# A change to a kernel

A Trainium2 kernel in raw Bass. Each change is traced through the code before it is run; then its result is given, and at the end why.

## The inputs

The reference program's inputs, by name, type and shape:

~~~text
x: float32 [4, 512, 512]
ctx_1024: float32 [4, 512, 256]
L0_xattn_in_proj_w: float32 [512, 256]
L0_xattn_conv_w: float32 [512, 1, 4]
L0_xattn_conv_b: float32 [512]
L0_xattn_x_proj_w: float32 [48, 512]
L0_xattn_dt_proj_w: float32 [512, 16]
L0_xattn_dt_proj_b: float32 [512]
L0_xattn_A_log: float32 [512, 16]
L0_xattn_D: float32 [512]
L0_ffn_gate_w: float32 [16, 512]
L0_ffn_sgate_w: float32 [1, 512]
L0_ffn_w13: float32 [16, 704, 512]
L0_ffn_w2: float32 [16, 512, 352]
L0_ffn_shared_gate_up_w: float32 [2816, 512]
L0_ffn_shared_down_w: float32 [512, 1408]
L1_xattn_in_proj_w: float32 [512, 256]
L1_xattn_conv_w: float32 [512, 4]
L1_xattn_conv_b: float32 [512]
L1_xattn_x_proj_w: float32 [48, 512]
L1_xattn_dt_proj_w: float32 [512, 16]
L1_xattn_dt_proj_b: float32 [512]
L1_xattn_A_log: float32 [512, 16]
L1_xattn_D: float32 [512]
L1_ffn_w_gate: float32 [2048, 512]
L1_ffn_w_up: float32 [2048, 512]
L1_ffn_w_down: float32 [512, 2048]
~~~

## The kernel

This version passes the check below. Parts that the changes do not touch are left out, as marked.

~~~python
import concourse.bass as bass
from concourse import mybir
from contextlib import ExitStack
F32 = mybir.dt.float32
F16 = mybir.dt.float16
BF16 = mybir.dt.bfloat16
I32 = mybir.dt.int32
U32 = mybir.dt.uint32
ALU = mybir.AluOpType
ACT = mybir.ActivationFunctionType
AX = mybir.AxisListType
ds = bass.ds
P = 128
B, L, H = 4, 512, 512
T = B * L
TT = T // P
DM = 256
DI, NS, DC, DR = 512, 16, 4, 16
KC = DI // P
HC = KC // 2
HK = H // P
E, TOPK, IE = 16, 4, 352
ISH = 1408
NSH = ISH // IE
CSH = ISH // P
TS = 256
NTS = T // TS
NU = NTS * CSH
# ... lines 29 to 32 left out
WE = 4 * 2 * IE + 3 * H
WC = HK * 2 * P + H
NEX = E + NSH
WS = 256.0
XS = 256.0
HS = 16.0
R = 4
WR = 3
IF = 2048
FC = IF // 512
FK = IF // P
STEPS = 2 * NS
EPS = 1e-5
ROUND = 12582912.0
ICH = [(0, 128), (128, 128), (256, 96)]
SHIFT = 2
# ... lines 49 to 51 left out
    first, end, out = (c - 2 * NSH) * P, IE - 2 * P, []
    at = first
# ... lines 54 to 60 left out
class Mem:
    def __init__(self, nc, ctx, tag):
        self.nc, self.ctx, self.tag, self.sems = nc, ctx, tag, []
    def sb(self, name, shape, dt=F32):
        return self.ctx.enter_context(self.nc.sbuf_tensor(f"{self.tag}_{name}", shape, dt))
    def ps(self, name, shape, dt=F32):
        return self.ctx.enter_context(self.nc.psum_tensor(f"{self.tag}_{name}", shape, dt))
    def sem(self, name):
        self.sems.append(self.ctx.enter_context(self.nc.semaphore(f"{self.tag}_{name}")))
        return self.sems[-1]
    def clear(self):
        with self.nc.Block() as block:
            @block.sync
            def _(sp):
                for s in self.sems:
                    sp.sem_clear(s)
class Ssm:
# ... lines 78 to 83 left out
        self.w_in = m.sb("w_in", [P, 2, DI])
        self.w_x = m.sb("w_x", [P, KC, 96 + DR])
        self.w_up = m.sb("w_up", [P, DI])
# ... lines 87 to 92 left out
        self.ident = m.sb("ident", [P, P])
# ... lines 94 to 100 left out
        self.hs = m.sb("hs", [P, R, HC, L])
# ... lines 102 to 115 left out
        self.loaded = m.sem("loaded")
# ... lines 117 to 131 left out
        self.q_rdy = m.sem("q_rdy")
        self.ln_rdy = m.sem("ln_rdy")
# ... lines 134 to 159 left out
        for dst, src in [(self.ident[:], d["ident"]), (self.sel[:], d["sel"][:, 0:NS if self.alone else 2 * NS, :]),
                         (self.w_in[:], d[f"w_in{l}"].rearrange("(k p) n -> p k n", p=P)),
                         (self.w_x[:], d[f"w_x{l}"].rearrange("(k p) n -> p k n", p=P)),
                         (self.w_up[96:96 + DR, :], d[f"w_up{l}"]),
                         (self.cw[:], d[f"cw{l}"].rearrange("(k p) n -> p k n", p=P)),
                         (self.cb[:], d[f"cb{l}"]), (self.db[:], d[f"db{l}"]), (self.Dv[:], d[f"D{l}"]),
# ... lines 166 to 231 left out
    def pe_sum(self, pe, s, j, last=False):
# ... lines 233 to 275 left out
        own = self.acc[:, h * HC:(h + 1) * HC, :]
        self.nc.scalar.activation(own, own, ACT.Exp, scale=-1.0).then_inc(self.e_rdy, 1)
    def act_ln(self, act, b, h):
        act.wait_ge(self.q_rdy, 2 * b + h + 1)
        own = self.tmp[:, h * HC:(h + 1) * HC, :]
        self.nc.scalar.activation(own, own, ACT.Ln, bias=1.0).then_inc(self.ln_rdy, 1)
# ... lines 282 to 299 left out
    def dve_start(self, dve):
        nc = self.nc
        dve.wait_ge(self.loaded, 160)
        for c in range(KC if self.alone else 0):
            nc.vector.tensor_scalar(self.diagD[:, c, :], self.ident[:], self.Dv[:, c:c + 1], None,
                                    ALU.mult).then_inc(self.diag_rdy, 1)
        nc.vector.memset(self.dA[:, :, :, 0:1], 0.0).then_inc(self.diag_rdy, 1)
        dve.sem_inc(self.bu_done, 1)
        dve.sem_inc(self.scan_done, self.ring)
# ... lines 309 to 318 left out
        V, q, part, rest, ps = self.nc.vector, 5 * b, self.bc3[:, b % self.dbl, :], self.low[64:96, :], self.bank_x()
# ... lines 320 to 329 left out
        V, e, t = self.nc.vector, self.acc[:, h * HC:(h + 1) * HC, :], self.tmp[:, h * HC:(h + 1) * HC, :]
# ... lines 331 to 335 left out
        V, own = self.nc.vector, slice(h * HC, (h + 1) * HC)
# ... lines 337 to 343 left out
        V, own = self.nc.vector, slice(h * HC, (h + 1) * HC)
# ... lines 345 to 368 left out
    def pool_y_init(self, pool, b):
        U = self.U[:, b % self.dbl, :, :]
# ... lines 371 to 375 left out
        Y = self.U[:, b % self.dbl, half * HC:(half + 1) * HC, :]
# ... lines 377 to 404 left out
        w_in = [m.sem(f"w_in{i}") for i in range(2)]
# ... lines 406 to 577 left out
            def _(pool):
                def low(j):
                    pool.wait_ge(ws_rdy, j + 1)
                    if j >= 2:
                        pool.wait_ge(w_out[j % 2], 32 * (j // 2))
                    nc.gpsimd.tensor_tensor(wlo[:, j % 2, :], wst[:, j % 2, :], whi[:, j % 2, :],
                                            ALU.subtract).then_inc(lo_rdy, 1)
                S.pool_start(pool)
                for at in EARLY:
                    low(chunk(-1, at))
                for s in range(NST):
                    b, _, _, at = place(s)
                    S.pool_step(pool, s, s % R)
                    if chunk(b, at) is not None:
                        low(chunk(b, at))
# ... lines 593 to 596 left out
        ident = m.sb("ident", [P, P])
        Y = m.sb("Y", [P, TT, L])
        xT = m.sb("xT", [P, 4, HK, P])
        st = m.sb("st", [P, 2, TT, 6])
        mv = m.sb("mv", [P, TT, 2])
        sd = m.sb("sd", [P, 2, TT])
        rstd = m.sb("rstd", [P, 2, TT])
        nmr = m.sb("nmr", [P, 2, TT])
        eps = m.sb("eps", [P, 1])
        G = m.sb("G", [P, TT, L])
        xn = m.sb("xn", [P, 4, H])
# ... lines 608 to 611 left out
        loaded = m.sem("loaded")
        y_in = [m.sem(f"y_in{i}") for i in range(B)]
        eps_rdy = m.sem("eps_rdy")
        st_rdy = m.sem("st_rdy")
        mv_rdy = m.sem("mv_rdy")
        sd_rdy = m.sem("sd_rdy")
        rs_rdy = m.sem("rs_rdy")
        ln_rdy = m.sem("ln_rdy")
        g_rdy = m.sem("g_rdy")
        yg_rdy = m.sem("yg_rdy")
        tr_rdy = m.sem("tr_rdy")
        x_rdy = m.sem("x_rdy")
        xn_rdy = m.sem("xn_rdy")
# ... lines 625 to 631 left out
            def _(sp):
                sp.dma_start(ident[:], d["ident"]).then_inc(loaded, 16)
                if l == 0:
                    sp.dma_start(wr[:], d["w_router"].rearrange("(k p) n -> p k n", p=P)).then_inc(loaded, 16)
                    for i in range(TT):
                        sp.wait_ge(xn_rdy, i + 1)
                        sp.dma_start(r["xn_d"][i * P:(i + 1) * P, :], xn[:, i % 4, :]).then_inc(xn_out[i % 4], 16)
                    for q in range(4):
                        sp.wait_ge(xn_out[q], 16 * TT // 4)
# ... lines 641 to 673 left out
                    nc.vector.scalar_tensor_tensor(out=nmr[:, 1, own], in0=r["mv"][:, own, 0], scalar=-1.0,
                                                   in1=rstd[:, 1, own], op0=ALU.mult, op1=ALU.mult).then_inc(ln_rdy, 1)
# ... lines 676 to 723 left out
            def _(pool):
                for i in range(TT):
                    pool.wait_ge(y_in[i // KC], 16)
                    pool.wait_ge(g_rdy, i + 1)
                    nc.gpsimd.tensor_tensor(Y[:, i, :], Y[:, i, :], G[:, i, :], ALU.mult).then_inc(yg_rdy, 1)
# ... lines 729 to 731 left out
                def y_transpose(b):
                    pe.wait_ge(yg_rdy, (b + 1) * KC)
                    for t in range(KC):
                        i = b * KC + t
                        if i >= 4:
                            pe.wait_ge(x_rdy, i - 3)
                        for c in range(KC):
                            tr = nc.tensor.transpose(pt[i % 4][:, c, :], Y[:, b * KC + c, t * P:(t + 1) * P], ident[:])
                        tr.then_inc(tr_rdy, 1)
# ... lines 741 to 764 left out
def routing(nc, d, r):
    with ExitStack() as ctx:
        m = Mem(nc, ctx, "rt")
        tri = m.sb("tri", [P, P])
        ones = m.sb("ones", [P, P])
# ... lines 770 to 789 left out
        pos = m.sb("pos", [P, TT, TOPK])
# ... lines 791 to 803 left out
        loaded = m.sem("loaded")
# ... lines 805 to 812 left out
        with nc.Block() as block:
# ... lines 814 to 830 left out
            def _(act):
                act.wait_ge(mx_rdy, 1)
                nc.scalar.activation(ex[:], ex[:], ACT.Exp).then_inc(e_rdy, 1)
                nc.scalar.activation(r["sig"][:], r["logit"][:, :, E], ACT.Sigmoid).then_inc(fin, 1)
            @block.vector
            def _(dve):
                n = [0]
                def own(ins):
                    ins.then_inc(step, 1)
                    n[0] += 1
                    dve.wait_ge(step, n[0])
# ... lines 842 to 885 left out
                V.tensor_copy(r["pos"][:], pos[:])
# ... lines 887 to 902 left out
                V.tensor_copy(r["first"][:], start[0:1, :])
# ... lines 904 to 906 left out
                dve.wait_ge(oh_used, TT * TOPK)
                own(V.tensor_copy(r["idx"][:], pi[:]))
            @block.tensor
            def _(pe):
                pe.wait_ge(loaded, 112)
                pe.wait_ge(m_rdy, 1)
                Mf = M[:].rearrange("p t e -> p (t e)")
                nc.tensor.matmul(pr_[:], tri[:], Mf, start=True, stop=True).then_inc(rk_rdy, 1)
                nc.tensor.matmul(pc[:], ones[:], Mf, start=True, stop=True).then_inc(rk_rdy, 1)
                G = TT * TOPK
                for g in range(G):
                    pe.wait_ge(oh_rdy, g + 1)
# ... lines 919 to 924 stand in the diff
        S = Ssm(nc, m, 1, d, dbl=1, ring=2, alone=False)
        ident = S.ident
        Wreg = r["Wreg"]
# ... lines 928 to 931 left out
        xtl = m.sb("xtl", [P, 2, HK, P], F16)
        hth = m.sb("hth", [P, 3, P], F16)
# ... lines 934 to 945 stand in the diff
        pg, pu, py = pgu[0][:, 0:IE], pgu[1][:, 0:IE], pys[0]
        ph = pys[1][:, 0:3 * P].rearrange("p (q n) -> p q n", q=3)
        w_in = m.sem("w_in")
# ... lines 949 to 959 left out
        s_dn = m.sem("s_dn")
        s_y = m.sem("s_y")
        xg_in = [m.sem(f"xg_in{i}") for i in range(2)]
        tx_rdy = m.sem("tx_rdy")
        xh_rdy = m.sem("xh_rdy")
        xl_rdy = m.sem("xl_rdy")
# ... lines 966 to 989 left out
        with nc.Block() as block:
# ... lines 991 to 1011 left out
            def _(pool):
                S.pool_start(pool)
                def fetch(g):
                    nc.gpsimd.indirect_dma_start(
                        out=xg[:, g % 2, :], out_offset=None, in_=r["xn_d"],
                        in_offset=bass.IndirectOffsetOnAxis(ap=r["idx"][:, g:g + 1], axis=0)).then_inc(xg_in[g % 2], 16)
                for slot in range(NU + NSTEP):
                    g = slot - NU
                    if g == -4:
                        pool.wait_ge(sx_tr, TT)
                        fetch(0)
                        fetch(1)
# ... lines 1024 to 1029 stand in the diff
                    s, half, n = step(b, at)
                    if at == PRO:
                        S.pool_y_init(pool, b)
                    else:
                        S.pool_add(pool, b, 1 - half, s - 1, (s - 1) % R)
                    S.pool_step(pool, s, s % R)
                    if at == PER - 1:
                        S.pool_add(pool, b, half, s, s % R)
            @block.tensor
            def _(pe):
# ... lines 1040 to 1094 left out
                def up(g, w, n, between):
                    pe.wait_ge(xl_rdy, g + 1)
                    pe.wait_ge(w_rdy, n)
                    for k in range(HK):
                        if k == 2:
                            between()
                        for xt, z in ((xth, 0), (xth, 1), (xtl, 0)):
                            for ps, o in ((pg, 0), (pu, IE)):
                                mm = nc.tensor.matmul(ps, xt[:, g % 2, k, :], w_of(w, z, P, k * 2 * IE + o, IE),
                                                      start=(k == 0 and z == 0 and xt is xth), stop=(k == HK - 1 and xt is xtl))
                    mm.then_inc(gu_rdy, 1)
# ... lines 1106 to 1109 left out
                for slot in range(NU + NSTEP):
# ... lines 1111 to 1124 left out
                    if g >= 0:
# ... lines 1126 to 1133 left out
                        if g >= 1:
# ... lines 1135 to 1140 stand in the diff
                        S.pe_in(pe, b, at)
# ... lines 1142 to 1161 left out
            def _(act):
# ... lines 1163 to 1200 left out
                for slot in range(NU + NSTEP):
# ... lines 1202 to 1242 left out
                        S.act_u(act, b)
# ... lines 1244 to 1249 stand in the diff
                    y_store(g)
                S.store_y(act, y_ssm, B - 1)
# ... lines 1252 to 1254 left out
            def _(dve):
                def sx_low(i):
# ... lines 1257 to 1259 left out
                    nc.vector.scalar_tensor_tensor(out=xsl[:, t % 2, :, own], in0=px[:], scalar=XS, in1=xsh[:, t % 2, :, own],
                                                   op0=ALU.mult, op1=ALU.subtract).then_inc(sx_lo, 1)
# ... lines 1262 to 1279 left out
                def x_lo(g):
                    dve.wait_ge(xh_rdy, g + 1)
                    nc.vector.scalar_tensor_tensor(out=xtl[:, g % 2, :, :], in0=px[:], scalar=XS, in1=xth[:, g % 2, :, :],
                                                   op0=ALU.mult, op1=ALU.subtract).then_inc(xl_rdy, 1)
# ... lines 1284 to 1288 left out
                def silu_up(g):
                    dve.wait_ge(sg_rdy, g + 1)
                    nc.vector.scalar_tensor_tensor(out=sg, in0=sg, scalar=1.0, in1=pg,
                                                   op0=ALU.add, op1=ALU.mult).then_inc(gt_rdy, 1)
                    dve.wait_ge(gt_rdy, g + 1)
                    nc.vector.scalar_tensor_tensor(out=hh, in0=pu, scalar=0.5 * HS / (XS * WS) ** 2, in1=sg,
# ... lines 1295 to 1300 stand in the diff
                for slot in range(NU + NSTEP):
                    g = slot - NU
# ... lines 1303 to 1319 left out
                    if g == 0:
# ... lines 1321 to 1330 stand in the diff
                        S.dve_split(dve, b)
                    if at in (7, 8):
                        S.dve_t(dve, b, at - 7)
                    if at in (8, 9):
                        S.dve_delta(dve, b, at - 8)
# ... lines 1336 to 1448 stand in the diff
        sx = m.sb("sx", [P, TT, 5])
        hm = m.sb("hm", [P, 2, FC])
        rnd = m.sb("rnd", [P, 1])
# ... lines 1452 to 1455 left out
        pg = [m.ps(f"pg{i}", [P, 512]) for i in range(2)]
# ... lines 1457 to 1466 stand in the diff
        xs_rdy = m.sem("xs_rdy")
        xr_rdy = m.sem("xr_rdy")
        xq_rdy = m.sem("xq_rdy")
        tx_rdy = m.sem("tx_rdy")
# ... lines 1471 to 1476 left out
        rnd_rdy = m.sem("rnd_rdy")
        hq_rdy = m.sem("hq_rdy")
        th_rdy = m.sem("th_rdy")
        hqT_rdy = m.sem("hqT_rdy")
# ... lines 1481 to 1494 stand in the diff
                n = [0]
                def own(ins):
# ... lines 1497 to 1508 stand in the diff
                    own(V.tensor_reduce(s[:, 0:1], xn[:, i % 2, :], AX.X, ALU.max, apply_absolute_value=True))
# ... lines 1510 to 1512 left out
                    V.reciprocal(s[:, 2:3], s[:, 1:2]).then_inc(xs_rdy, 1)
                def add(i):
# ... lines 1515 to 1523 stand in the diff
                        dve.wait_ge(sg_rdy, g + 1)
                        V.scalar_tensor_tensor(out=own_f, in0=pu[g % 2][:], scalar=sx[:, i, 4:5], in1=own_f,
                                               op0=ALU.mult, op1=ALU.mult).then_inc(gh_rdy, 1)
# ... lines 1527 to 1532 stand in the diff
                    own(V.tensor_scalar(s[:, 1:2], s[:, 0:1], 1.0 / 127.0, EPS, ALU.mult, ALU.add))
                    V.tensor_scalar(s[:, 3:4], s[:, 1:2], wsc[:, 2:3], None, ALU.mult)
                    V.reciprocal(s[:, 2:3], s[:, 1:2]).then_inc(s_rdy, 1)
# ... lines 1536 to 1539 left out
                    for a in range(2):
                        half = slice(a * IF // 2, (a + 1) * IF // 2)
                        dve.wait_ge(rnd_rdy, 2 * i + a + 1)
                        V.tensor_scalar(hq[:, i % 2, half], gg[:, i % 2, half], -ROUND, 127.0, ALU.add,
                                        ALU.min).then_inc(hq_rdy, 1)
                    if i:
                        add(i - 1)
# ... lines 1547 to 1560 stand in the diff
                    act.wait_ge(xs_rdy, i + 1)
                    nc.scalar.activation(xi, xi, ACT.Identity, bias=rnd[:], scale=sx[:, i, 2:3]).then_inc(xr_rdy, 1)
                def x_evac(i):
                    act.wait_ge(tx_rdy, i + 1)
                    nc.scalar.copy(xqT[:, i % 2, :, :], pt[0][:, 0:HK, :]).then_inc(xqT_rdy, 1)
                def h_evac(i, a):
# ... lines 1567 to 1579 stand in the diff
                        nc.scalar.activation(gg[:, i % 2, f * 512:(f + 1) * 512], pg[g % 2][:], ACT.Silu,
                                             scale=sx[:, i, 3:4]).then_inc(sg_rdy, 1)
                        if f == 0 and i + 1 < TT:
# ... lines 1583 to 1589 stand in the diff
                    act.wait_ge(s_rdy, i + 1)
                    for a in range(2):
                        half = gg[:, i % 2, a * IF // 2:(a + 1) * IF // 2]
# ... lines 1593 to 1609 stand in the diff
                        pe.wait_ge(hqT_rdy, 2 * (i - 2) + 1)
                    for k in range(HK):
                        tr = nc.tensor.transpose(pt[0][:, k, :], xq[:, i % 2, k * P:(k + 1) * P], ident[:])
                    tr.then_inc(tx_rdy, 1)
                def h_transpose(i, a):
# ... lines 1615 to 1619 left out
                    for k in range(8):
                        o = (8 * a + k) * P
                        tr = nc.tensor.transpose(pt[a][:, k, :], hq[:, i % 2, o:o + P], ident[:])
                    tr.then_inc(th_rdy, 1)
# ... lines 1624 to 1637 stand in the diff
                        if g >= 2:
                            pe.wait_ge(gh_rdy, g - 1)
                        for ps, w in ((pg, 0), (pu, 1)):
                            for k in range(HK):
                                mm = nc.tensor.matmul(ps[g % 2][:], xqT[:, i % 2, k, :], Wq[w][:, k, f * 512:(f + 1) * 512],
                                                      start=(k == 0), stop=(k == HK - 1))
# ... lines 1644 to 1649 stand in the diff
                        down(i - 1)
# ... lines 1651 to 1653 left out
def bass_program(nc, d, out):
# ... lines 1655 to 1658 left out
    y_ssm = nc.dram_tensor("y_ssm", (T, L), F32).ap()
    with ExitStack() as ctx:
        m = Mem(nc, ctx, "all")
        X = m.sb("X", [P, TT, H])
        ssm_first(nc, d, X, y_ssm)
# ... lines 1664 to 1669 stand in the diff
            "w8": m.sb("w8", [P, TT, 8]),
            "pos": m.sb("pos", [P, TT, TOPK], U32),
            "idx": m.sb("idx", [P, NSTEP], U32),
            "tab": m.sb("tab", [1, 2, NSTEP], I32),
            "first": m.sb("first", [1, E], I32),
# ... lines 1675 to 1677 left out
        with nc.sbuf_tensor("all_Wreg", [P, 2 * CSH * WC], F16) as Wreg:
# ... lines 1679 to 1689 stand in the diff
    c = np.ascontiguousarray
# ... lines 1691 to 1734 left out
        up = w13[e].reshape(2 * IE, HK, P).transpose(2, 1, 0)
# ... lines 1736 to 1752 left out
~~~

## The check

Each version is built for the chip and then run in the instruction-level simulator with its race detector on. The run must end, and the outputs must be finite and agree with the reference within bounds. A version can fail by a data race, a semaphore race, a deadlock, NaN or inf, wrong values, a read of memory that it has not written, or a refusal by the build. The simulator fills memory that was never written with NaN and refuses most reads of bytes that still belong to an earlier tile.

## Change 1, to the kernel above

~~~diff
--- before.py
+++ after.py
@@ -919,6 +919,96 @@
                     nc.tensor.matmul(pi[:], ohp[:, g % 4, :], ohs[:, g % 4, :], start=(g == 0),
                                      stop=(g == G - 1)).then_inc(oh_used, 1)
         m.clear()
+class Ternary:
+    N = 24
+    ABS, TOTAL, ROUNDS = 3, 36, 40
+    LEAD = 3
+    def __init__(self, nc, m, d, r, xs, rest, hs, px_of):
+        self.nc, self.r, self.px_of = nc, r, px_of
+        self.src = [d[n].rearrange("(k p) (h n) -> p k h n", p=P, h=2) for n in ("w_gate", "w_up")]
+        self.src.append(d["w_down"].rearrange("(g h k p) n -> p g h k n", h=2, k=2, p=P))
+        self.W = [xs[:, 0, :], xs[:, 1, :]] + [rest[:, i * IF:(i + 1) * IF].bitcast(F32) for i in range(2)]
+        flat = hs[:].rearrange("p a b c -> p (a b c)")
+        self.q = flat[:, 0:IF // 2].bitcast(BF16)
+        self.ones = m.sb("tones", [P, P])
+        self.sum = m.sb("tsum", [P, 3, 8])
+        self.tot = m.sb("ttot", [P, 3])
+        self.inv = m.sb("tinv", [P, 3])
+        self.rnd = m.sb("trnd", [P, 2])
+        self.w_in = [m.sem(f"tw_in{i}") for i in range(4)]
+        self.set_rdy = m.sem("tset_rdy")
+        self.abs_rdy = m.sem("tabs_rdy")
+        self.tot_rdy = m.sem("ttot_rdy")
+        self.all_rdy = m.sem("tall_rdy")
+        self.sc_rdy = m.sem("tsc_rdy")
+        self.up_rdy = m.sem("tup_rdy")
+        self.clip_rdy = m.sem("tclip_rdy")
+        self.q_rdy = m.sem("tq_rdy")
+        self.q_out = m.sem("tq_out")
+    def job(self, g):
+        for z, first, num, den in ((0, self.ABS, 3, 4), (1, self.ROUNDS, 2, 3)):
+            n = g - first
+            if n >= 0 and (n == 0 or n * num // den > (n - 1) * num // den) and n * num // den < self.N:
+                return z, n * num // den
+        return None
+    def act_load(self, act, j):
+        n, w = j % self.N, self.W[j % 4]
+        if j >= 4:
+            last = j - 4
+            if last < self.N:
+                act.wait_ge(self.abs_rdy, last + 1)
+            else:
+                act.wait_ge(self.q_rdy, last - self.N + 1)
+        z, k, h = n // 8, n % 8 // 2, n % 2
+        if z == 2:
+            w = w.rearrange("p (k n) -> p k n", k=2)
+        act.dma_start(w, self.src[z][:, k, h]).then_inc(self.w_in[j % 4], 16)
+    def act_abs(self, act, j):
+        act.wait_ge(self.w_in[j % 4], 16 * (j // 4 + 1))
+        if j:
+            act.wait_ge(self.abs_rdy, j)
+        self.nc.scalar.activation(self.q, self.W[j % 4], ACT.Abs,
+                                  accum_out=self.sum[:, j // 8, j % 8:j % 8 + 1]).then_inc(self.abs_rdy, 1)
+    def act_up(self, act, n):
+        j = self.N + n
+        act.wait_ge(self.w_in[j % 4], 16 * (j // 4 + 1))
+        if n == 0:
+            act.wait_ge(self.sc_rdy, 2)
+        w = self.W[j % 4]
+        self.nc.scalar.activation(w, w, ACT.Identity, bias=self.rnd[:, 0:1],
+                                  scale=self.inv[:, n // 8:n // 8 + 1]).then_inc(self.up_rdy, 1)
+    def pool_clip(self, pool, n):
+        w = self.W[(self.N + n) % 4]
+        pool.wait_ge(self.up_rdy, n + 1)
+        self.nc.gpsimd.tensor_scalar(w, w, ROUND + 1.0, ROUND - 1.0, ALU.min, ALU.max).then_inc(self.clip_rdy, 1)
+    def act_out(self, act, n):
+        act.wait_ge(self.clip_rdy, n + 1)
+        if n:
+            act.wait_ge(self.q_out, 16 * n)
+        self.nc.scalar.activation(self.q, self.W[(self.N + n) % 4], ACT.Identity,
+                                  bias=self.rnd[:, 1:2]).then_inc(self.q_rdy, 1)
+    def act_store(self, act, n):
+        z, k, h = n // 8, n % 8 // 2, n % 2
+        act.wait_ge(self.q_rdy, n + 1)
+        act.dma_start(self.r["wq_d"][z][:, k, h * IF // 2:(h + 1) * IF // 2], self.q).then_inc(self.q_out, 16)
+    def dve_start(self, dve):
+        self.nc.vector.memset(self.ones[:], 1.0).then_inc(self.set_rdy, 1)
+        self.nc.vector.memset(self.rnd[:, 0:1], ROUND).then_inc(self.set_rdy, 1)
+        self.nc.vector.memset(self.rnd[:, 1:2], -ROUND).then_inc(self.set_rdy, 1)
+    def dve_total(self, dve):
+        dve.wait_ge(self.abs_rdy, self.N)
+        self.nc.vector.reduce_sum(self.tot[:], self.sum[:], AX.X).then_inc(self.tot_rdy, 1)
+    def pe_total(self, pe):
+        pe.wait_ge(self.tot_rdy, 1)
+        pe.wait_ge(self.set_rdy, 3)
+        self.nc.tensor.matmul(self.px_of()[:, 0, 0:3], self.ones[:], self.tot[:], start=True, stop=True).then_inc(self.all_rdy, 1)
+        pe.wait_ge(self.sc_rdy, 1)
+    def dve_scale(self, dve):
+        V, wsc = self.nc.vector, self.r["wsc"]
+        dve.wait_ge(self.all_rdy, 1)
+        V.tensor_scalar(wsc[:], self.px_of()[:, 0, 0:3], 1.0 / (H * IF), EPS, ALU.mult, ALU.add).then_inc(self.sc_rdy, 1)
+        dve.wait_ge(self.sc_rdy, 1)
+        V.reciprocal(self.inv[:], wsc[:]).then_inc(self.sc_rdy, 1)
 def experts_and_ssm(nc, d, r, X, y_ssm):
     with ExitStack() as ctx:
         m = Mem(nc, ctx, "moe")
@@ -934,12 +1024,13 @@
         htl = m.sb("htl", [P, 3, P], F16)
         yo = m.sb("yo", [P, 2, H])
         sigs = m.sb("sigs", [P, TT])
-        xsh = m.sb("xsh", [P, 2, HK, TS], F16)
-        xsl = m.sb("xsl", [P, 2, HK, TS], F16)
+        xs_ = m.sb("xsp", [P, 2, 2 * HK * TS // 2])
+        xsh, xsl = [xs_[:, z, :].bitcast(F16).rearrange("p (t k n) -> p t k n", t=2, k=HK) for z in range(2)]
         sgs = m.sb("sgs", [P, 2, IE])
         sg, hh = sgs[:, 0, :], sgs[:, 1, :]
-        hsh = m.sb("hsh", [P, 3, TS], F16)
-        hsl = m.sb("hsl", [P, 3, TS], F16)
+        hs_ = m.sb("hsp", [P, 2, 3, TS], F16)
+        hsh, hsl = hs_[:, 0, :, :], hs_[:, 1, :, :]
+        Q = Ternary(nc, m, d, r, xs_, Wreg[:, WR * 2 * WE:], hs_, px_of=lambda: px)
         pgu = [m.ps(f"pgu{i}", [P, 512]) for i in range(2)]
         pys = [m.ps(f"pys{i}", [P, H]) for i in range(2)]
         px = m.ps("px", [P, HK, P])
@@ -1024,6 +1115,8 @@
                     if 0 <= g < NSTEP - 2:
                         pool.wait_ge(tx_rdy, g + 1)
                         fetch(g + 2)
+                    if g >= 0 and Q.job(g) and Q.job(g)[0] == 1:
+                        Q.pool_clip(pool, Q.job(g)[1])
                     b, at = entry(slot)
                     if at is None or at < PRO:
                         continue
@@ -1135,6 +1228,9 @@
                             h_transpose(g - 1)
                     else:
                         spread_b()
+                    if g == Q.TOTAL:
+                        pe.wait_ge(xl_rdy, g + 1)
+                        Q.pe_total(pe)
                     if -1 <= g < NSTEP - 1:
                         x_transpose(g + 1)
                     if at is not None and at < KC:
@@ -1244,6 +1340,24 @@
                     if at in (6, 7):
                         for c in range(2):
                             S.act_z(act, b, 2 * (at - 6) + c)
+                    if g == 1:
+                        act.wait_ge(s_dn, NU)
+                        for j in range(Q.LEAD):
+                            Q.act_load(act, j)
+                    job = Q.job(g) if g >= 0 else None
+                    if g >= 2 and Q.job(g - 2) and Q.job(g - 2)[0] == 1:
+                        Q.act_store(act, Q.job(g - 2)[1])
+                    if g >= 1 and Q.job(g - 1) and Q.job(g - 1)[0] == 1:
+                        Q.act_out(act, Q.job(g - 1)[1])
+                    if job:
+                        z, j = job
+                        if z == 0:
+                            Q.act_abs(act, j)
+                        else:
+                            Q.act_up(act, j)
+                    if job and z * Q.N + j + Q.LEAD < 2 * Q.N:
+                        Q.act_load(act, z * Q.N + j + Q.LEAD)
+                act.wait_ge(Q.q_out, 16 * Q.N)
                 h_hi(NSTEP - 1)
                 for g in range(NSTEP - 2, NSTEP):
                     y_evac(g)
@@ -1295,6 +1409,7 @@
                                                    op0=ALU.mult, op1=ALU.mult).then_inc(hh_rdy, 1)
                 nc.vector.tensor_scalar(sigs[:], r["sig"][:], 1.0 / (HS * WS), None, ALU.mult).then_inc(sg_scl, 1)
                 S.dve_start(dve)
+                Q.dve_start(dve)
                 dve.wait_ge(sg_scl, 1)
                 sx_low(0)
                 sx_low(1)
@@ -1321,10 +1436,14 @@
                         sh_y(NTS - 1)
                     if g >= 1:
                         h_lo(g - 1)
+                    if g == Q.TOTAL:
+                        Q.dve_scale(dve)
                     if -1 <= g < NSTEP - 1:
                         x_lo(g + 1)
                     if g >= 0:
                         silu_up(g)
+                    if g == Q.TOTAL - 1:
+                        Q.dve_total(dve)
                     if at is not None and at < KC:
                         S.dve_conv(dve, b, at)
                     if at == 6:
@@ -1336,113 +1455,24 @@
                         S.dve_du(dve, b, at - 8)
                 h_lo(NSTEP - 1)
         m.clear()
-def combine(nc, d, r, X, Wq, wsc):
-    with ExitStack() as ctx:
-        m = Mem(nc, ctx, "comb")
-        NR = 8
-        NP = 3 * 4
-        yr = m.sb("yr", [P, NR, H])
-        W = m.sb("W", [P, NP, IF])
-        ones = m.sb("ones", [P, P])
-        wsum = m.sb("wsum", [P, 3, 4])
-        wtot = m.sb("wtot", [P, 3])
-        inv = m.sb("inv", [P, 3])
-        rnd = m.sb("rnd", [P, 2])
-        pa = m.ps("pa", [P, 4])
-        got = [m.sem(f"got{i}") for i in range(NR)]
-        used = m.sem("used")
-        w_in = [m.sem(f"w_in{i}") for i in range(NP)]
-        ones_in = m.sem("ones_in")
-        abs_rdy = m.sem("abs_rdy")
-        tot_rdy = m.sem("tot_rdy")
-        all_rdy = m.sem("all_rdy")
-        sc_rdy = m.sem("sc_rdy")
-        rnd_rdy = m.sem("rnd_rdy")
-        up_rdy = m.sem("up_rdy")
-        clip_rdy = m.sem("clip_rdy")
-        wq_rdy = m.sem("wq_rdy")
-        src = [d[n].rearrange("(k p) n -> k p n", p=P)[k] for n in ("w_gate", "w_up") for k in range(4)]
-        src += [d["w_down"].rearrange("(g k p) n -> g p k n", k=4, p=P)[k] for k in range(4)]
-        with nc.Block() as block:
-            @block.sync
-            def _(sp):
-                sp.dma_start(ones[:], d["ones"]).then_inc(ones_in, 16)
-                for n in range(NP):
-                    dst = W[:, n, :] if n < 8 else W[:, n, :].rearrange("p (k n) -> p k n", k=4)
-                    sp.dma_start(dst, src[n]).then_inc(w_in[n], 16)
-            @block.gpsimd
-            def _(pool):
-                for g in range(TT * TOPK):
-                    i, k = g // TOPK, g % TOPK
-                    if g >= NR:
-                        pool.wait_ge(used, g - NR + 1)
-                    nc.gpsimd.indirect_dma_start(
-                        out=yr[:, g % NR, :], out_offset=None, in_=r["y_d"],
-                        in_offset=bass.IndirectOffsetOnAxis(ap=r["pos"][:, i, k:k + 1], axis=0)).then_inc(got[g % NR], 16)
-            @block.tensor
-            def _(pe):
-                pe.wait_ge(ones_in, 16)
-                pe.wait_ge(tot_rdy, 1)
-                nc.tensor.matmul(pa[:, 0:3], ones[:], wtot[:], start=True, stop=True).then_inc(all_rdy, 1)
-            @block.scalar
-            def _(act):
-                def up(n):
-                    nc.scalar.activation(W[:, n, :], W[:, n, :], ACT.Identity, bias=rnd[:, 0:1],
-                                         scale=inv[:, n // 4:n // 4 + 1]).then_inc(up_rdy, 1)
-                act.wait_ge(rnd_rdy, 2)
-                act.wait_ge(sc_rdy, 2)
-                up(0)
-                for n in range(NP):
-                    if n + 1 < NP:
-                        up(n + 1)
-                    act.wait_ge(clip_rdy, n + 1)
-                    nc.scalar.activation(Wq[n // 4][:, n % 4, :], W[:, n, :], ACT.Identity,
-                                         bias=rnd[:, 1:2]).then_inc(wq_rdy, 1)
-            @block.vector
-            def _(dve):
-                V = nc.vector
-                V.memset(rnd[:, 0:1], ROUND).then_inc(rnd_rdy, 1)
-                V.memset(rnd[:, 1:2], -ROUND).then_inc(rnd_rdy, 1)
-                def magnitude(n):
-                    dve.wait_ge(w_in[n], 16)
-                    V.tensor_reduce(wsum[:, n // 4, n % 4:n % 4 + 1], W[:, n, :], AX.X, ALU.add,
-                                    apply_absolute_value=True).then_inc(abs_rdy, 1)
-                def total():
-                    dve.wait_ge(abs_rdy, NP)
-                    V.reduce_sum(wtot[:], wsum[:], AX.X).then_inc(tot_rdy, 1)
-                def scales():
-                    dve.wait_ge(all_rdy, 1)
-                    V.tensor_scalar(wsc[:], pa[:, 0:3], 1.0 / (H * IF), EPS, ALU.mult, ALU.add).then_inc(sc_rdy, 1)
-                    dve.wait_ge(sc_rdy, 1)
-                    V.reciprocal(inv[:], wsc[:]).then_inc(sc_rdy, 1)
-                def clip(n):
-                    dve.wait_ge(up_rdy, n + 1)
-                    V.tensor_scalar(W[:, n, :], W[:, n, :], ROUND + 1.0, ROUND - 1.0, ALU.min, ALU.max).then_inc(clip_rdy, 1)
-                for g in range(TT * TOPK):
-                    i, k = g // TOPK, g % TOPK
-                    dve.wait_ge(got[g % NR], 16 * (g // NR + 1))
-                    if k:
-                        dve.wait_ge(used, g)
-                    V.scalar_tensor_tensor(out=X[:, i, :], in0=yr[:, g % NR, :], scalar=r["w8"][:, i, k:k + 1],
-                                           in1=X[:, i, :], op0=ALU.mult, op1=ALU.add).then_inc(used, 1)
-                    if 1 <= g <= NP:
-                        magnitude(g - 1)
-                    if g == NP:
-                        total()
-                    if g == NP + 2:
-                        scales()
-                    if NP + 4 <= g < 4 * NP + 4 and g % 3 == 1:
-                        clip((g - NP - 4) // 3)
-        m.clear()
-def quant_ffn(nc, d, r, X, Wq, wsc, out):
+def tail(nc, d, r, X, y_ssm, out):
     with ExitStack() as ctx:
         m = Mem(nc, ctx, "ffn")
+        NR = 16
+        Wq = [m.sb(f"Wq{i}", [P, 4, IF], BF16) for i in range(3)]
+        wsc = r["wsc"]
+        yr = m.sb("yr", [P, NR, H])
+        Y = m.sb("Y", [P, 2, KC, L])
+        G = m.sb("G", [P, 2, KC, L])
         ident = m.sb("ident", [P, P], BF16)
+        ident_f = m.sb("ident_f", [P, P])
         eps = m.sb("eps", [P, 1])
-        mv = r["mv"]
-        sd = m.sb("sd", [P, TT])
-        rstd = m.sb("rstd", [P, TT])
-        nmr = m.sb("nmr", [P, TT])
+        warm = m.sb("warm", [P, 1])
+        st = m.sb("st", [P, 2, TT, 6])
+        mv = m.sb("mv", [P, 2, TT, 2])
+        sd = m.sb("sd", [P, 2, TT])
+        rstd = m.sb("rstd", [P, 2, TT])
+        nmr = m.sb("nmr", [P, 2, TT])
         xn = m.sb("xn", [P, 2, H])
         xq = m.sb("xq", [P, 2, H], BF16)
         xqT = m.sb("xqT", [P, 2, HK, P], BF16)
@@ -1457,10 +1487,27 @@
         pu = [m.ps(f"pu{i}", [P, 512]) for i in range(2)]
         pt = [m.ps(f"pt{i}", [P, 8, P], BF16) for i in range(2)]
         pd = m.ps("pd", [P, H])
+        py = m.ps("py", [P, KC, P])
         loaded = m.sem("loaded")
+        w_in = [m.sem(f"w_in{i}") for i in range(3)]
+        y_in = [m.sem(f"y_in{i}") for i in range(B)]
+        got = [m.sem(f"got{i}") for i in range(NR)]
+        used = m.sem("used")
+        c_st = m.sem("c_st")
+        c_mv = m.sem("c_mv")
+        c_sd = m.sem("c_sd")
+        c_rs = m.sem("c_rs")
+        c_ln = m.sem("c_ln")
+        g_rdy = m.sem("g_rdy")
+        yg_rdy = m.sem("yg_rdy")
+        tr_rdy = m.sem("tr_rdy")
+        xa_rdy = m.sem("xa_rdy")
+        a_st = m.sem("a_st")
+        a_mv = m.sem("a_mv")
+        a_sd = m.sem("a_sd")
+        a_rs = m.sem("a_rs")
+        a_ln = m.sem("a_ln")
         eps_rdy = m.sem("eps_rdy")
-        sd_rdy = m.sem("sd_rdy")
-        ln_rdy = m.sem("ln_rdy")
         step = m.sem("step")
         xn_rdy = m.sem("xn_rdy")
         rnd_set = m.sem("rnd_set")
@@ -1481,14 +1528,81 @@
         dn_rdy = m.sem("dn_rdy")
         x_rdy = m.sem("x_rdy")
         o_out = m.sem("o_out")
+        COMBINED = {0: (5, 6, 7), 1: (8,), 2: (9,), 3: (10, 11), 4: (12,), 5: (13,), 6: (14,), 7: (15,)}
+        FETCHED = {0: (9,), 1: (10, 11), 2: (12,), 3: (13,), 4: (14,), 5: (15,)}
+        GATED = {(1, 2): 0, (1, 3): 1, (2, 0): 2, (2, 1): 3}
+        def gate_at(b, t, f):
+            first = (1, 0) if b == 0 else (0, 2)
+            if b + 1 < B and t == first[0] and 0 <= f - first[1] < 2:
+                return [(b + 1) * KC + 2 * (f - first[1]) + j for j in range(2)]
+            return []
+        def root_at(b, t, f):
+            return b + 1 < B and (t, f) == ((0, 3) if b == 0 else (0, 1))
+        ybank = [py] + [p[:].rearrange("p (k t) -> p k t", k=KC) for p in (pg[0], pg[1], pu[0])]
+        def y_bank(i):
+            return ybank[i] if i < KC else py
         with nc.Block() as block:
             @block.sync
             def _(sp):
+                def load_y(b):
+                    sp.dma_start(Y[:, b % 2, :, :], y_ssm[b * L:(b + 1) * L, :].rearrange("(k p) t -> p k t", p=P))\
+                      .then_inc(y_in[b], 16)
                 sp.dma_start(ident[:], d["ident_bf"]).then_inc(loaded, 16)
-                for i in range(TT):
+                sp.dma_start(ident_f[:], d["ident"]).then_inc(loaded, 16)
+                load_y(0)
+                sp.wait_ge(used, 2 * TOPK)
+                for z in range(2):
+                    sp.dma_start(Wq[z][:], r["wq_d"][z]).then_inc(w_in[z], 16)
+                load_y(1)
+                sp.dma_start(Wq[2][:], r["wq_d"][2]).then_inc(w_in[2], 16)
+                for b in range(2, B):
+                    sp.wait_ge(tr_rdy, KC * (b - 1))
+                    load_y(b)
+                    for i in range(KC * (b - 2), KC * (b - 1)):
+                        sp.wait_ge(x_rdy, i + 1)
+                        sp.dma_start(out[i * P:(i + 1) * P, :], X[:, i, :]).then_inc(o_out, 16)
+                for i in range(KC * (B - 2), TT):
                     sp.wait_ge(x_rdy, i + 1)
                     sp.dma_start(out[i * P:(i + 1) * P, :], X[:, i, :]).then_inc(o_out, 16)
                 sp.wait_ge(o_out, 16 * TT)
+            @block.gpsimd
+            def _(pool):
+                def fetch(i):
+                    for k in range(TOPK):
+                        g = i * TOPK + k
+                        if g >= NR:
+                            pool.wait_ge(used, g - NR + 1)
+                        nc.gpsimd.indirect_dma_start(
+                            out=yr[:, g % NR, :], out_offset=None, in_=r["y_d"],
+                            in_offset=bass.IndirectOffsetOnAxis(ap=r["pos"][:, i, k:k + 1], axis=0)).then_inc(got[g % NR], 16)
+                def y_gate(i):
+                    b, t = divmod(i, KC)
+                    if t == 0:
+                        pool.wait_ge(y_in[b], 16)
+                    pool.wait_ge(g_rdy, i + 1)
+                    y = Y[:, b % 2, t, :]
+                    nc.gpsimd.tensor_tensor(y, y, G[:, b % 2, t, :], ALU.mult).then_inc(yg_rdy, 1)
+                def x_clip(i):
+                    pool.wait_ge(xr_rdy, i + 1)
+                    if i >= 2:
+                        pool.wait_ge(tx_rdy, i - 1)
+                    nc.gpsimd.tensor_scalar(xq[:, i % 2, :], xn[:, i % 2, :], -ROUND, 127.0, ALU.add,
+                                            ALU.min).then_inc(xq_rdy, 1)
+                for i in range(KC + 1):
+                    fetch(i)
+                for i in range(KC):
+                    y_gate(i)
+                for i in range(KC + 1, 2 * KC + 1):
+                    fetch(i)
+                for i in range(TT):
+                    b, t = divmod(i, KC)
+                    if i + 1 < TT:
+                        x_clip(i + 1)
+                    for f in range(FC):
+                        for j in gate_at(b, t, f):
+                            y_gate(j)
+                    for j in FETCHED.get(i, ()):
+                        fetch(j)
             @block.vector
             def _(dve):
                 V = nc.vector
@@ -1497,12 +1611,36 @@
                     ins.then_inc(step, 1)
                     n[0] += 1
                     dve.wait_ge(step, n[0])
-                V.memset(rnd[:], ROUND).then_inc(rnd_set, 1)
-                V.memset(eps[:], EPS).then_inc(eps_rdy, 1)
-                dve.wait_ge(sd_rdy, 1)
-                own(V.reciprocal(rstd[:], sd[:]))
-                V.scalar_tensor_tensor(out=nmr[:], in0=mv[:, :, 0], scalar=-1.0, in1=rstd[:], op0=ALU.mult,
-                                       op1=ALU.mult).then_inc(ln_rdy, 1)
+                def weighted(i, k):
+                    g = i * TOPK + k
+                    dve.wait_ge(got[g % NR], 16 * (g // NR + 1))
+                    if k:
+                        dve.wait_ge(used, g)
+                    V.scalar_tensor_tensor(out=X[:, i, :], in0=yr[:, g % NR, :], scalar=r["w8"][:, i, k:k + 1],
+                                           in1=X[:, i, :], op0=ALU.mult, op1=ALU.add).then_inc(used, 1)
+                def combined(i):
+                    dve.wait_ge(used, (i + 1) * TOPK)
+                    V.bn_stats(st[:, 0, i, :], X[:, i, :]).then_inc(c_st, 1)
+                    dve.wait_ge(c_st, i + 1)
+                    V.bn_aggr(mv[:, 0, i, :], st[:, 0, i, :]).then_inc(c_mv, 1)
+                def combine(i):
+                    for k in range(TOPK):
+                        weighted(i, k)
+                    combined(i)
+                def norm(q, b, sd_in, rs, ln):
+                    at = slice(b * KC, (b + 1) * KC)
+                    dve.wait_ge(sd_in, b + 1)
+                    V.reciprocal(rstd[:, q, at], sd[:, q, at]).then_inc(rs, 1)
+                    dve.wait_ge(rs, b + 1)
+                    V.scalar_tensor_tensor(out=nmr[:, q, at], in0=mv[:, q, at, 0], scalar=-1.0, in1=rstd[:, q, at],
+                                           op0=ALU.mult, op1=ALU.mult).then_inc(ln, 1)
+                def gated(i):
+                    dve.wait_ge(tr_rdy, i + 1)
+                    V.tensor_tensor(X[:, i, :], X[:, i, :], y_bank(i)[:].rearrange("p k t -> p (k t)"), ALU.add).then_inc(xa_rdy, 1)
+                    dve.wait_ge(xa_rdy, i + 1)
+                    V.bn_stats(st[:, 1, i, :], X[:, i, :]).then_inc(a_st, 1)
+                    dve.wait_ge(a_st, i + 1)
+                    V.bn_aggr(mv[:, 1, i, :], st[:, 1, i, :]).then_inc(a_mv, 1)
                 def x_scale(i):
                     s = sx[:, i, :]
                     dve.wait_ge(xn_rdy, i + 1)
@@ -1515,9 +1653,21 @@
                     dve.wait_ge(dn_rdy, i + 1)
                     V.scalar_tensor_tensor(out=X[:, i, :], in0=pd[:], scalar=sh[:, i, 3:4], in1=X[:, i, :],
                                            op0=ALU.mult, op1=ALU.add).then_inc(x_rdy, 1)
+                V.memset(rnd[:], ROUND).then_inc(rnd_set, 1)
+                V.memset(eps[:], EPS).then_inc(eps_rdy, 1)
+                for i in range(KC):
+                    combine(i)
+                norm(0, 0, c_sd, c_rs, c_ln)
+                combine(KC)
+                for i in range(KC):
+                    gated(i)
+                norm(1, 0, a_sd, a_rs, a_ln)
                 x_scale(0)
+                dve.wait_ge(xr_rdy, 1)
+                V.tensor_scalar(xq[:, 0, :], xn[:, 0, :], -ROUND, 127.0, ALU.add, ALU.min).then_inc(xq_rdy, 1)
                 x_scale(1)
                 for i in range(TT):
+                    b, t = divmod(i, KC)
                     dve.wait_ge(xs_rdy, i + 1)
                     for f in range(FC):
                         g, own_f = i * FC + f, gg[:, i % 2, f * 512:(f + 1) * 512]
@@ -1527,6 +1677,21 @@
                         dve.wait_ge(gh_rdy, g + 1)
                         V.tensor_reduce(hm[:, i % 2, f:f + 1], own_f, AX.X, ALU.max,
                                         apply_absolute_value=True).then_inc(mx_rdy, 1)
+                        tiles = COMBINED.get(i, ())
+                        if len(tiles) == 3:
+                            if f < 3:
+                                combine(tiles[f])
+                        else:
+                            for j in tiles:
+                                weighted(j, f)
+                                if f == TOPK - 1:
+                                    combined(j)
+                        if root_at(b, t, f):
+                            norm(0, b + 1, c_sd, c_rs, c_ln)
+                        if b + 1 < B and (t, f) in GATED:
+                            gated((b + 1) * KC + GATED[t, f])
+                        if b + 1 < B and (t, f) == (2, 2):
+                            norm(1, b + 1, a_sd, a_rs, a_ln)
                     s = sh[:, i, :]
                     dve.wait_ge(mx_rdy, (i + 1) * FC)
                     own(V.reduce_max(s[:, 0:1], hm[:, i % 2, :], AX.X))
@@ -1547,14 +1712,25 @@
                 add(TT - 1)
             @block.scalar
             def _(act):
-                act.wait_ge(eps_rdy, 1)
-                nc.scalar.activation(sd[:], mv[:, :, 1], ACT.Sqrt, bias=eps[:]).then_inc(sd_rdy, 1)
-                act.wait_ge(ln_rdy, 1)
+                def root(q, b, mv_in, sd_out):
+                    at = slice(b * KC, (b + 1) * KC)
+                    act.wait_ge(mv_in, (b + 1) * KC)
+                    nc.scalar.activation(sd[:, q, at], mv[:, q, at, 1], ACT.Sqrt, bias=eps[:]).then_inc(sd_out, 1)
+                def gate_of(i):
+                    b, t = divmod(i, KC)
+                    if t == 0:
+                        act.wait_ge(c_ln, b + 1)
+                        if b >= 2:
+                            act.wait_ge(yg_rdy, (b - 1) * KC)
+                    nc.scalar.activation(G[:, b % 2, t, :], X[:, i, :], ACT.Silu, bias=nmr[:, 0, i:i + 1],
+                                         scale=rstd[:, 0, i:i + 1]).then_inc(g_rdy, 1)
                 def layernorm(i):
+                    if i % KC == 0:
+                        act.wait_ge(a_ln, i // KC + 1)
                     if i >= 2:
                         act.wait_ge(xq_rdy, i - 1)
-                    nc.scalar.activation(xn[:, i % 2, :], X[:, i, :], ACT.Identity, bias=nmr[:, i:i + 1],
-                                         scale=rstd[:, i:i + 1]).then_inc(xn_rdy, 1)
+                    nc.scalar.activation(xn[:, i % 2, :], X[:, i, :], ACT.Identity, bias=nmr[:, 1, i:i + 1],
+                                         scale=rstd[:, 1, i:i + 1]).then_inc(xn_rdy, 1)
                 def x_round(i):
                     xi = xn[:, i % 2, :]
                     act.wait_ge(xn_rdy, i + 1)
@@ -1567,13 +1743,23 @@
                     act.wait_ge(th_rdy, 2 * i + a + 1)
                     nc.scalar.copy(hqT[:, i % 2, 8 * a:8 * a + 8, :], pt[a][:]).then_inc(hqT_rdy, 1)
                 act.wait_ge(rnd_set, 1)
+                act.wait_ge(eps_rdy, 1)
+                nc.scalar.activation(warm[:], eps[:], ACT.Sqrt)
+                root(0, 0, c_mv, c_sd)
+                for i in range(KC):
+                    gate_of(i)
+                nc.scalar.activation(warm[:], eps[:], ACT.Sqrt)
+                root(1, 0, a_mv, a_sd)
                 layernorm(0)
                 layernorm(1)
                 x_round(0)
                 x_evac(0)
                 for i in range(TT):
+                    b, t = divmod(i, KC)
                     for f in range(FC):
                         g = i * FC + f
+                        if b + 1 < B and (t, f) == (2, 2):
+                            root(1, b + 1, a_mv, a_sd)
                         act.wait_ge(gu_rdy, g + 1)
                         if i >= 2:
                             act.wait_ge(hq_rdy, 2 * (i - 1))
@@ -1583,7 +1769,11 @@
                             x_round(i + 1)
                         if i and f in (1, 2):
                             h_evac(i - 1, f - 1)
-                        if f == 2 and i + 2 < TT:
+                        if root_at(b, t, f):
+                            root(0, b + 1, c_mv, c_sd)
+                        for j in gate_at(b, t, f):
+                            gate_of(j)
+                        if f == 3 and i + 2 < TT:
                             layernorm(i + 2)
                     if i + 1 < TT:
                         x_evac(i + 1)
@@ -1593,17 +1783,17 @@
                         nc.scalar.activation(half, half, ACT.Identity, bias=rnd[:], scale=sh[:, i, 2:3]).then_inc(rnd_rdy, 1)
                 for a in range(2):
                     h_evac(TT - 1, a)
-            @block.gpsimd
-            def _(pool):
-                for i in range(TT):
-                    pool.wait_ge(xr_rdy, i + 1)
-                    if i >= 2:
-                        pool.wait_ge(tx_rdy, i - 1)
-                    nc.gpsimd.tensor_scalar(xq[:, i % 2, :], xn[:, i % 2, :], -ROUND, 127.0, ALU.add,
-                                            ALU.min).then_inc(xq_rdy, 1)
             @block.tensor
             def _(pe):
-                pe.wait_ge(loaded, 16)
+                pe.wait_ge(loaded, 32)
+                def y_transpose(i):
+                    b, t = divmod(i, KC)
+                    pe.wait_ge(yg_rdy, (b + 1) * KC)
+                    if i >= KC:
+                        pe.wait_ge(xa_rdy, i)
+                    for c in range(KC):
+                        tr = nc.tensor.transpose(y_bank(i)[:, c, :], Y[:, b % 2, c, t * P:(t + 1) * P], ident_f[:])
+                    tr.then_inc(tr_rdy, 1)
                 def x_transpose(i):
                     pe.wait_ge(xq_rdy, i + 1)
                     if i >= 2:
@@ -1624,14 +1814,21 @@
                 def down(i):
                     if i:
                         pe.wait_ge(x_rdy, i)
+                    else:
+                        pe.wait_ge(w_in[2], 16)
                     for k in range(FK):
                         if k % 8 == 0:
                             pe.wait_ge(hqT_rdy, 2 * i + k // 8 + 1)
                         mm = nc.tensor.matmul(pd[:], hqT[:, i % 2, k, :], Wq[2][:, k // 4, (k % 4) * H:(k % 4 + 1) * H],
                                               start=(k == 0), stop=(k == FK - 1))
                     mm.then_inc(dn_rdy, 1)
+                for i in range(KC):
+                    y_transpose(i)
                 x_transpose(0)
+                for z in range(2):
+                    pe.wait_ge(w_in[z], 16)
                 for i in range(TT):
+                    b, t = divmod(i, KC)
                     pe.wait_ge(xqT_rdy, i + 1)
                     for f in range(FC):
                         g = i * FC + f
@@ -1644,6 +1841,8 @@
                         mm.then_inc(gu_rdy, 1)
                         if i and f in (1, 2):
                             h_transpose(i - 1, f - 1)
+                        if b + 1 < B and (t, f) in GATED:
+                            y_transpose((b + 1) * KC + GATED[t, f])
                     if i + 1 < TT:
                         x_transpose(i + 1)
                     if i:
@@ -1664,6 +1863,8 @@
         r = {
             "xn_d": nc.dram_tensor("xn_d", (T, H), F32).ap(),
             "y_d": nc.dram_tensor("y_d", (NSLOT, H), F32).ap(),
+            "wq_d": nc.dram_tensor("wq_d", (3, P, 4, IF), BF16).ap(),
+            "wsc": m.sb("wsc", [P, 3]),
             "mv": m.sb("mv", [P, TT, 2]),
             "logit": m.sb("logit", [P, TT, E + 1]),
             "sig": m.sb("sig", [P, TT]),
@@ -1679,11 +1880,7 @@
             r["Wreg"] = Wreg
             routing(nc, d, r)
             experts_and_ssm(nc, d, r, X, y_ssm)
-        Wq = [m.sb(f"Wq{i}", [P, 4, IF], BF16) for i in range(3)]
-        wsc = m.sb("wsc", [P, 3])
-        combine(nc, d, r, X, Wq, wsc)
-        gate(nc, 1, d, X, y_ssm, r)
-        quant_ffn(nc, d, r, X, Wq, wsc, out)
+        tail(nc, d, r, X, y_ssm, out)
 def layouts(inputs):
     import numpy as np
     a = {k: np.asarray(v) for k, v in inputs.items()}
~~~

### Trace

1. The diff, hunk by hunk.
   - New class `Ternary` (Q): four fp32 `W` slots (two in `xs_`, two in `Wreg` past `WR*2*WE`), `q` over `hs_`, and 13 or so new semaphores.
   - `xsh/xsl` become views of `xsp` and `hsh/hsl` views of `hsp`.
   - Pool gains `pool_clip`; PE gains `pe_total` into `px`; ACT gains load, abs, up, out and store; DVE gains set, total and scale.
   - `combine`, `gate(1)` and `quant_ffn` are replaced by `tail`, with `yr` of 16 slots, `Y`, `G`, `Wq`, bank `py`, and COMBINED/FETCHED/GATED schedules.
   - `r` gains `wq_d` and `wsc`.

2. Shapes of Q. `xsp` is [P, 2, 2048] fp32, since 2*HK*TS//2 = 2*4*256/2 = 1024. So `xs[:,0,:]` holds 1024 fp32, which is 2048 F16 = 2*4*256, right. `src` z<2 is `(k p) (h n)` with n = 1024, so a [P,1024] load matches. For `w_down`, 2048 rows = g4·h2·k2·128, and `src[2][:, k, h]` on the result "p g h k n" gives [P,2,512] against `w` [P,2,512]. Good. `rest[:, i*IF:(i+1)*IF]` is 2048 F16 = 1024 fp32.

3. Does `rest` fit? `Wreg` has 2*CSH*WC columns: CSH = 11, WC = 4*2*128+512 = 1536, so 33792. WE = 2816+1536 = 4352; WR*2*WE = 26112. The remainder is 7680 ≥ 4096. The ring uses 3 slots of 2*WE for routed experts, below 26112. The shared weights occupy the whole region first; ACT waits `s_dn, NU` before the first load. `hs_` holds 2*3*256 = 1536 F16; `q` takes 1024 F16 bitcast BF16, [P,1024]. `flat` of `hs[:]` "p a b c" has four dims, right.

4. Are the reads of `xsh/xsl` and `hsh/hsl` done at that point? NU = 8*11 = 88 units. `s_dn` at NU names the last shared down matmul, judging by the name; PE completes in order, so the earlier gate/up matmuls that read `xsh` are done too. The increment line is left out.

5. `job`. ABS=3, N=24: n*3//4 reaches 24 at n = 32. n=0→0, n=1→0 (none), n=2→1, n=3→2, n=4→3. Last 23 at n=31 (93//4=23; n=30 gives 22), so g=34. z=1 starts at 40: n*2//3: 0, none(0), 1, 2, none... 23 at n=35 (70//3=23; 34 gives 22), g=75. NSTEP is at least 64+15=79 or so (8192 pair rows / 128 = 64, plus E): 80 would cover stores at g=77. ABS jobs end at 34, so phases do not overlap. `dve_total` at g=35 waits `abs_rdy` 24: ready at ACT g=34. TOTAL=36.

6. Loads: at g=1, j=0..2. Job j loads j+3 after `act_abs(j)`. `act_load(3)` has no wait, slot 3 free. `act_load(4)` after abs(1): waits `abs_rdy` ≥ 1, abs(0) done. Load 27 (last=23) after abs... j+3=27 at z=1 j=0: 24+0+3=27, waits `abs_rdy` 24. Loads 24,25,26 come at z=0 j=21..23, waiting on abs 21..23. Load 28 at up(1): last=24, waits `q_rdy` 1. Is `act_out(0)` issued before? up(0) at g=40, out(0) at g=41, up(1) at g=42, so yes. Load 29 at up(2), g=43: needs `q_rdy` 2, out(1) is issued at g-1=42, so at g=43 before. Load 30 at up(3): n=5, g=45, out(2) at 44. Every out precedes the next up on ACT.

7. `act_out(n)` waits `q_out` 16n, meaning store n-1 was issued. store(0) at g=42, out(1) at g=43: the store is issued. up(1) g=42, up(2) g=43: at g=44, `act_store(1)` then `act_out(2)`, in printed order. Store precedes out in the slot. Good. The first out overwrites `q` after abs 23, which is same-engine write after write; `clip_rdy` derives from up(0), and load 27 waited `abs_rdy` 24 after up(0). Up(0) waits `sc_rdy` 2, which descends from `abs_rdy` 24. Closed.

8. Counted semaphores shared across phases: `w_in[j%4]` gets one load at a time per slot; each next load to the slot follows the consumption of the former. `act_abs` waits `abs_rdy` j, ordering `q` rewrites. Does the first abs writing `q` collide with `hsh` reads? Covered by `s_dn`. The DVE writer of `hsl` precedes the PE read.

9. `pool_clip` at Pool g: waits `up_rdy` n+1 from ACT g. Does ACT at g need anything from Pool after g? `act_out` for n is at ACT g+1, waiting `clip_rdy`. Pool's clip sits before its `pool_step` of slot g. ACT's up comes at the end of slot g, after S work on ACT. Could ACT's slot work before `act_up` need Pool's step of slot g? `act_u` and similar feed step s for the scan; exp feeds DVE. Those would need earlier Pool results through the ring R=4. No printed line makes ACT in slot g wait for Pool's slot g step. Clip is a tensor_scalar on SBUF, legal on Pool.

10. `pe_total` at g=36: PE waits `xl_rdy` 37 (x tile 36 consumed from `px`, by DVE `x_lo(36)` in slot 35), then `tot_rdy` 1. DVE `dve_total` sits at slot 35 after `silu_up(35)`, before slot 36. `dve_total` waits `abs_rdy` 24 from ACT slot 34, issued. PE then waits `sc_rdy` 1. DVE at slot 36: `h_lo(35)` then `dve_scale`. `h_lo(35)` needs `h_transpose(35)`: PE issues `h_transpose(g-1)` before `pe_total` in slot 36, and ACT's h_hi(35) comes in its slot 36 or earlier. ACT in slot 36 would not wait on `x_transpose(37)` before h_hi? The hidden order has `h_lo(g-1)` before `x_lo(g+1)` on DVE, matching. `dve_scale` reads `px` before PE's `x_transpose(37)`: ordered by `sc_rdy` 1. `px[:,0,0:3]` fp32 and `px_of` is a lambda resolved late; `px` is assigned later. Fine. ACT's own read of px (x_hi) is before `xl_rdy` through `xh_rdy`.

11. Moving to `tail`: SBUF space. In bytes per partition: X 32768; Wq 3*16384 = 49152; yr 16*2048 = 32768; Y 2*4*2048 = 16384; G 16384; ident 256; ident_f 512; xn 4096; xq 2048; xqT 2048; gg 2*2048*4 = 16384; hq (BF16) 8192; hqT 8192; r small, about 2.5 KiB. Sum: 32768+49152 = 81920; +32768 = 114688; +32768 = 147456; +768 = 148224; +8192 = 156416; +16384 = 172800; +16384 = 189184; about 192 KB with extras. Under about 208 KiB. PSUM: pg2, pu2, pt2, pd, py = 8 banks.

12. In `experts_and_ssm` the growth is `tones` 512 plus small, roughly 700 bytes; the views keep sizes. The total cannot be formed from printed lines.

13. `tail` banks. `ybank` for i<4: py, pg0, pg1, pu0. For i≥4, py with wait `xa_rdy` i. `pg[0]` is first matmul'd for g=0 after `x_transpose(0)`, which waits `xq_rdy` 1, which follows `gated(3)` on DVE. `pg`, `pu` reads are complete. pg[:] reshapes "p (k t)" 512. `y_bank(i)[:]` on an AP or tensor works; `y_bank(i)[:, c, :]` also.

14. `xq_rdy` increments: DVE tile 0, Pool tiles 1..15 through `x_clip(i+1)`. `x_clip(1)` waits `xr_rdy` 2; tile 0's increment happens on DVE before x_scale(1), and xr_rdy 2 needs `xs_rdy` 2 from x_scale(1), so ordered. Pool's `x_clip` waits `tx_rdy` i-1.

15. Pool schedule: fetch 0..4 (g to 19; g≥16 waits `used` 1..4), y_gate 0..3 waiting `g_rdy`, then fetch 5..8 waiting `used` up to 20 (g=35). `used`=20 after combine(4). That is done before `gated(0)`; fine. y_gate(0) needs c_ln, from norm(0,0) after combine 3. Fine. fetch(8) g=35 waits 20. Then i=0: x_clip(1), then fetch(9) waits `used` 24 (g=39→24): tiles through 5. DVE i=0,f=0 combine(5) gives 24. i=1: x_clip(2), gate_at(0,1,0)= y_gate(4),(5). FETCHED 1: 10, 11 need `used` 28, 32 → tiles 6, 7 done in i=0. i=2: 12 needs 36, tile 8 in i=1. 3: 13 needs 40, tile 9 at i=2. 4: 14 needs 44, tile 10; 5: 15 needs 48, tile 11 at i=3. Good.

16. At i=3 DVE does `weighted(10,f)` and `weighted(11,f)` interleaved: both in `tiles=(10,11)`. `weighted(j,k)` waits `used, g` only if k, with g = j*4+k. At f=1, j=10: `used` before is 40+2 = 42; g=41: satisfied. But X[10] f=0 was the 41st increment: used≥41 holds. j=11, f=0 increments to 42. At f=1, j=11: g=45; `used` so far is 40 + 2 (f=0) + 1 (j=10,f=1) = 43. The wait for 45 can only be met by increments from later DVE instructions. DVE alone increments `used`.

17. Could `used` be higher by then? Tiles 0..4 give 20, i=0 gives 5, 6, 7 →32, i=1 →36, i=2 →40. At i=3, f=0 →42; f=1 `weighted(10,1)` →43; then `dve.wait_ge(used, 45)`. DVE stands for ever. The in-order queue never reaches another increment. Is len(tiles)==3? No, it is 2, so the else branch runs the interleaving. The fault is certain.

18. Remaining places: `GATED` for b=0 next batch needs tiles 4..7 combined by root_at(0,0,3): 4 before the loop and 5, 6, 7 in i=0 f<3, c_mv 8. For b=1: root at (0,1) of i=4 needs 8..11, which lies past the hang. `sp` waits `used` 8 before the `Wq` loads, reachable. PE, ACT and Pool stop in turn once DVE stops.

19. Weighing. The Q phase shows ordered slots and counts, and the banks and slots of `tail` close. The first failure met is DVE at i=3, f=1 waiting `used` 45 with only 43 possible, on every schedule. The forecast is a deadlock.

Verdict before the run: it deadlocks (chance of passing: 3 in 100).

### Result

The version deadlocked.

~~~text
DeadlockException: Deadlock detected!
simulate(): machine quiescent with 42 timeline(s) still parked — deadlock:
  core 0 I-31085: parked on SemWait { wait: SyncWait { sync_type: semaphore, id: 200, ant_name: Some("ffn_x_rdy"), wait_mode: sem_ge_imm, wait_value: Some(3), wait_reg: None }, receive_overhead_ns: 0 }
  core 0 I-31355: parked on SemWait { wait: SyncWait { sync_type: semaphore, id: 181, ant_name: Some("ffn_xr_rdy"), wait_mode: sem_ge_imm, wait_value: Some(6), wait_reg: None }, receive_overhead_ns: 8 }
  core 0 I-31804: parked on SemWait { wait: SyncWait { sync_type: semaphore, id: 109, ant_name: Some("ffn_used"), wait_mode: sem_ge_imm, wait_value: Some(45), wait_reg: None }, receive_overhead_ns: 7 }
  core 0 I-32556: parked on SemWait { wait: SyncWait { sync_type: semaphore, id: 173, ant_name: Some("ffn_s_rdy"), wait_mode: sem_ge_imm, wait_value: Some(4), wait_reg: None }, receive_overhead_ns: 8 }
  core 0 I-33228: parked on SemWait { wait: SyncWait { sync_type: semaphore, id: 175, ant_name: Some("ffn_gh_rdy"), wait_mode: sem_ge_imm, wait_value: Some(15), wait_reg: None }, receive_overhead_ns: 29 }
[cut]
~~~

## Trying a fix

Steps 16 and 17 found it: the wait of `ffn_used` for 45 is `weighted(11, 1)` on the vector engine, with 43 increments made. The other printed waits follow; the list is cut. The repair is to issue the products in order of `g`, as Pool's `used` waits also assume.

~~~diff
--- before.py
+++ after.py
@@ -1683,7 +1683,8 @@
                                 combine(tiles[f])
                         else:
-                            for j in tiles:
-                                weighted(j, f)
-                                if f == TOPK - 1:
+                            for q in range(f * len(tiles), (f + 1) * len(tiles)):
+                                j, k = tiles[q // TOPK], q % TOPK
+                                weighted(j, k)
+                                if k == TOPK - 1:
                                     combined(j)
                         if root_at(b, t, f):
~~~

At `i` = 3 the products now run as `g` = 40 to 47, two per `f`, so each wait of `used` for `g` finds exactly that count. Single-tile entries keep their order. Pool's slot waits again name the product that read the slot, and `c_mv` reaches 12 before `root(0, 2, ...)`. No semaphore or space is added. The risk lies in batches 2 and 3, never reached before, and in the output values; their printed counts close. Chance of passing: 87 in 100.

The patched version passed the check.

The pass confirms that issuing `used` in `g` order ends the hang. It does not test the hunk on a chip. The patch cures the fault, adds no wait, and gives up only the alternation of tiles 10 and 11. No other `COMBINED` entry holds two tiles. The forecast's "batches 2 and 3, never reached before" is too wide: tiles 8 and 9 of batch 2 come from `1: (8,), 2: (9,)`, and were combined before the hang.

## Why change 1 failed

The rule: on a strict-FIFO queue, which the Trainium skill says the Vector engine has, a wait for a count that cannot be reached without later instructions of that queue never ends. Before the change, `combine` ran `for g in range(TT * TOPK)`, so counts and products kept one order. A chip would hang too, since the skill's hang guide names unsatisfiable waits as a cause; that was not run.

The trace in hindsight. The trace's forecast was right, and by the real cause: steps 16 and 17 decided it. Step 2 is false in one number: "`xsp` is [P, 2, 2048] fp32". Its last dimension is 2*HK*TS//2 = 2*4*256/2 = 1024, as the rest of that step uses. Step 6's "out(1) is issued at g-1=42" names the slot of `up(1)`; `act_out(1)` runs in slot 43, as step 7 has it. Step 11's 2.5 KiB for `r` is low: the printed tiles take 2124 + 12*NSTEP bytes, about 3 KiB with the 78 slots that the last store needs, and the sum stays under its limit.

Steps 4, 9 and 10 rest on left-out lines for `s_dn`, the ACT slot order and `h_hi`; step 5 guesses NSTEP. The pass of the patched version, whose patch leaves those parts alone, settles them for the checker only. Step 12 left the space total open; the build got through to simulation.

To carry over. When work guarded by a cumulative semaphore count is spread over loop slots, list the issue order for every slot that holds more than one item. Compare each wait value with the increments issued before it on that queue, plus those that other queues can make without anything issued after the wait.
